# Causal multi-head attention with rotary embedding, gated by a feed-forward branch

A Trainium2 kernel in raw Bass, and a series of changes to it. Each change is traced through the code, then its result is given.

Five engine programs run side by side and are ordered by semaphores whose awaited counts are computed from the batch `b` and the head group `g`. The first phase loops over eight batches: it normalises `x_all`, runs the feed-forward and QKV matmuls, and splits the rotated Q and K into three bf16 parts in `parts`, which has one half per batch parity. SP copies these parts to the DRAM tensor `scratch` with six DMAs per batch and later loads them into the four slots of `QA` and `KA`. The second phase walks 32 head groups with `step(b, g)`, ten score tiles per group, through two rings of three PSUM banks: banks 0 to 2 feed the exponentials, and banks 3 to 5 feed the row maxima of the group two steps ahead. Bank 6 gathers the weighted values, bank 7 serves the transposes and the projection, and `finish` on GpSimd applies the gate and the residual before `store` writes the batch out.

## The inputs

The reference program's inputs, by name, type and shape:

~~~text
L0_attn_x: float32 [8, 512, 128]
L0_attn_w_qkv: float32 [128, 384]
L0_attn_w_proj: float32 [128, 128]
L0_attn_b_proj: float32 [128]
L0_ffn_w_gate: int32 [384, 128]
L0_ffn_w_up: int32 [384, 128]
L0_ffn_w_down: int32 [128, 384]
~~~

## The kernel

This version passes the check below.

~~~python
import concourse.bass as bass
from concourse import mybir
from contextlib import ExitStack
B, S, D = 8, 512, 128
H, DH = 16, 8
HID = 384
P = 128
TB = S // P
NT = B * TB
HC = HID // P
GH = 4
NG = H // GH
GROUPS = B * NG
NPROD = 6
ROWS = NPROD * DH
SHIFT_ROW = 96
PAIRS = ("hml", "hm", "h")
TILES = 10
RING = 3
M_BANK, O_BANK, X_BANK = 3, 6, 7
EPS = 1e-5
MASKED = -1.0e9
def wait(eng, sem, value):
    if isinstance(value, int) and value <= 0:
        return
    eng.wait_ge(sem, value)
def wait_apart(eng, sem, value, met, met_value):
    if not isinstance(value, int):
        value = eng.to_reg(value)
    eng.wait_ge(met, met_value)
    wait(eng, sem, value)
def exists(b, g):
    return not isinstance(b, int) or 0 <= NG * b + g < GROUPS
def attn_ffn_block(nc, x, w_qkv, w_proj, b_proj, w_gate, w_up, w_down,
                   cos_t, sin_t, ident_f, ident_h, mask_h, scratch, out):
    fp32 = mybir.dt.float32
    bf16 = mybir.dt.bfloat16
    i32 = mybir.dt.int32
    ALU = mybir.AluOpType
    ACT = mybir.ActivationFunctionType
    AX = mybir.AxisListType
    SCALE = float(DH) ** -0.5
    x_v = x.rearrange("b (t p) d -> p (b t) d", p=P)
    out_v = out.rearrange("b (t p) d -> p (b t) d", p=P)
    ctx = ExitStack()
    with ctx:
        def sb(name, shape, dt=fp32):
            return ctx.enter_context(nc.sbuf_tensor(name, shape, dt))
        def sem(name):
            return ctx.enter_context(nc.semaphore(name))
        cosT, sinT = sb("cosT", [P, S]), sb("sinT", [P, S])
        idf, idh = sb("idf", [P, P]), sb("idh", [P, P], bf16)
        maskh = sb("maskh", [P, P], bf16)
        wqkv, wqk = sb("wqkv", [P, 3 * D]), sb("wqk", [P, 2, D])
        wp, bias = sb("wp", [P, D]), sb("bias", [P, D])
        wgT, wuT, wdT = sb("wgT", [P, HC, P]), sb("wuT", [P, HC, P]), sb("wdT", [P, HC, P])
        x_all = sb("x_all", [P, NT, D])
        gate_all = sb("gate_all", [P, NT, D])
        v_all = sb("v_all", [P, NT, D])
        stats, t6 = sb("stats", [P, NT, 6]), sb("t6", [P, 4, NT])
        mean, rstd = sb("mean", [P, NT]), sb("rstd", [P, NT])
        xnT = sb("xnT", [P, S])
        thf = sb("thf", [P, S])
        ropc, rops, roped, rest = (sb("ropc", [P, 2, S]), sb("rops", [P, 2, S]),
                                   sb("roped", [P, 2, S]), sb("rest", [P, 2, S]))
        parts = sb("parts", [P, 2, 2, 3, S], bf16)
        QA, KA = sb("QA", [P, NG, GH, S], bf16), sb("KA", [P, NG, GH, S], bf16)
        PT = sb("PT", [P, 2, GH, 1280])
        Vb = sb("Vb", [P, TB, 2, GH, 2, 32])
        rmax, nmax = sb("rmax", [P, 2, GH, TB]), sb("nmax", [P, 3, GH * TB])
        msp, mT = sb("msp", [P, 8, GH * TB], bf16), sb("mT", [3 * GH * TB, 2, P], bf16)
        OS, rl, AN, AT = sb("OS", [P, S]), sb("rl", [P, TB, 8]), sb("AN", [P, TB, D]), sb("AT", [P, S])
        sS, fo = sb("sS", [P, TB, D]), sb("fo", [P, TB, D])
        pt_flat = PT[:, :, :, :].rearrange("p a h c -> p (a h c)")
        xn = pt_flat[:, 0:S].rearrange("p (t d) -> p t d", d=D)
        wi = pt_flat[:, S:S + 3 * HID].bitcast(i32).rearrange("p (w c k) -> p w c k", w=3, c=HC)
        wf = pt_flat[:, S + 3 * HID:S + 6 * HID].rearrange("p (w c k) -> p w c k", w=3, c=HC)
        fo1 = S + 6 * HID
        th, ups, t1, hT = (pt_flat[:, fo1 + i * HC * S:fo1 + (i + 1) * HC * S].rearrange("p (c s) -> p c s", c=HC)
                           for i in range(4))
        bank = [ctx.enter_context(nc.psum_tensor(f"bank{i}", [P, S], fp32)) for i in range(8)]
        consts_in, wi_in, x_in = sem("consts_in"), sem("wi_in"), [sem(f"x_in{i}") for i in range(4)]
        dve_prep, pool_prep = sem("dve_prep"), sem("pool_prep")
        var_ready, std_ready, xn_ready = sem("var_ready"), sem("std_ready"), sem("xn_ready")
        wf_ready, wT_done, wT_ready = sem("wf_ready"), sem("wT_done"), sem("wT_ready")
        tp_done, xnT_ready = sem("tp_done"), sem("xnT_ready")
        gate_done, up_done, th_ready, up_copied, t1_ready, h_ready = (
            sem("gate_done"), sem("up_done"), sem("th_ready"), sem("up_copied"), sem("t1_ready"), sem("h_ready"))
        down_done, thf_ready, g_stored = sem("down_done"), sem("thf_ready"), sem("g_stored")
        q_done, k_done, v_done, v_stored = sem("q_done"), sem("k_done"), sem("v_done"), sem("v_stored")
        q_roped, k_roped, roped_ready = sem("q_roped"), sem("k_roped"), sem("roped_ready")
        hi_ready, rest_ready, mid_ready, lo_ready = (
            sem("hi_ready"), sem("rest_ready"), sem("mid_ready"), sem("lo_ready"))
        parts_written = sem("parts_written")
        aug_in = [sem(f"aug_in{i}") for i in range(NG)]
        shift_in = [sem("shift_in0"), sem("shift_in1")]
        e_done, exp_done, m_done, red_done = sem("e_done"), sem("exp_done"), sem("m_done"), sem("red_done")
        masked, pv_done, o_copied, vb_ready = sem("masked"), sem("pv_done"), sem("o_copied"), sem("vb_ready")
        shift_chain, msp_ready, mt_done, mt_copied = (
            sem("shift_chain"), sem("msp_ready"), sem("mt_done"), sem("mt_copied"))
        tr_done, rl_ready, norm_ready, ant_done, at_copied = (
            sem("tr_done"), sem("rl_ready"), sem("norm_ready"), sem("ant_done"), sem("at_copied"))
        proj_done, s_ready, sg_ready, f_ready, out_written = (
            sem("proj_done"), sem("s_ready"), sem("sg_ready"), sem("f_ready"), sem("out_written"))
        block = ctx.enter_context(nc.Block())
        def at_parity(t, b):
            return t[:, b % 2] if isinstance(b, int) else t[:, bass.ds(b % 2, 1)].rearrange("p o q a s -> p (o q) a s")
        def exp_blocks(k):
            if k < 4:
                return [(0, k, 0)]
            if k < 8:
                return [(0, k - 4, 1), (384, k - 4, 3)]
            return [(0, 2 * (k - 8), 2), (256, 2 * (k - 8) + 1, 2)]
        def max_blocks(k):
            pair, r = divmod(k, 5)
            if r < 2:
                return [(0, 2 * pair + r, 3)]
            if r < 4:
                return [(0, 2 * pair + r - 2, 2), (384, 2 * pair + r - 2, 0)]
            return [(0, 2 * pair, 1), (256, 2 * pair + 1, 1)]
        def freed(b, g, k):
            tile = TILES * (g % NG) + k
            return b * (TILES * NG) + TILES * g + k + (0 if tile == 0 else 1 - RING)
        def ring(g, k):
            return (TILES * (g % NG) + k) % RING
        KEY_COL = {0: 0, 1: 512, 3: 896, 2: 1024}
        def attention_steps(eng, step, tail=lambda: None):
            step(-1, 2)
            tail()
            step(-1, 3)
            for g in range(2 * NG):
                step(g // NG, g % NG)
            with eng.Fori(2, B - 1) as b:
                for g in range(NG):
                    step(b, g)
            for g in range(NG):
                step(B - 1, g)
            for g in range(3):
                step(B, g)
        @block.sync
        def _(sp):
            for i in range(4):
                sp.dma_start(x_all[:, 8 * i:8 * i + 8, :], x_v[:, 8 * i:8 * i + 8, :]).then_inc(x_in[i], 16)
            sp.dma_start(wi[:, 0, :, :], w_gate.rearrange("(c p) k -> p c k", p=P)).then_inc(wi_in, 16)
            sp.dma_start(wi[:, 1, :, :], w_up.rearrange("(c p) k -> p c k", p=P)).then_inc(wi_in, 16)
            sp.dma_start(wi[:, 2, :, :], w_down.rearrange("p (c k) -> p c k", c=HC)).then_inc(wi_in, 16)
            def write_parts(b):
                wait_apart(sp, parts_written, b * 96, wi_in, 48)
                wait_apart(sp, lo_ready, b + 1, wi_in, 48)
                row = 0
                for n, names in enumerate(PAIRS):
                    m = len(names)
                    dst_q = scratch[b, 0, row:row + m * DH].rearrange("(a d) h t -> (d h) a t", a=m)
                    dst_k = scratch[b, 1, row:row + m * DH].rearrange("(a d) h t -> (d h) a t", a=m)
                    sp.dma_start(dst_q, at_parity(parts, b)[:, 0, 0:m, :]).then_inc(parts_written, 16)
                    sp.dma_start(dst_k, at_parity(parts, b)[:, 1, n:n + 1, :].broadcast_to([P, m, S])).then_inc(parts_written, 16)
                    row += m * DH
            write_parts(0)
            with sp.Fori(1, B - 1) as b:
                write_parts(b)
            def load_aug(b, g):
                if not exists(b, g):
                    return
                bb, slot = b + g // NG, g % NG
                first = (slot // 2) * 8 + slot % 2
                wait_apart(sp, e_done, b * (TILES * NG) + TILES * (g - NG + 1), wi_in, 48)
                for side, dst in ((0, QA), (1, KA)):
                    sp.dma_start(dst[0:ROWS, slot, :, :],
                                 scratch[bb, side, :, first:first + 7:2, :]).then_inc(aug_in[slot], 16)
            def step(b, g):
                load_aug(b, g + 3)
                if exists(b, g + 1):
                    gn = g + 1
                    wait_apart(sp, mt_copied, b * NG + gn + 1, wi_in, 48)
                    wait_apart(sp, e_done, b * (TILES * NG) + TILES * (gn - NG + 1), wi_in, 48)
                    for part in range(3):
                        sp.dma_start(QA[SHIFT_ROW + part:SHIFT_ROW + part + 1, gn % NG, :, :].rearrange("o h (i q) -> o (h i) q", q=P),
                                     mT[16 * part:16 * part + 16, gn % 2, :]).then_inc(shift_in[gn % 2], 16)
                if g == 3 and exists(b, 0) and (not isinstance(b, int) or b >= 1):
                    store(b - 1)
            def store(b):
                wait_apart(sp, f_ready, b + 1, wi_in, 48)
                sp.dma_start(out_v[:, bass.ds(b * TB, TB), :], fo[:, :, :]).then_inc(out_written, 16)
            sp.wait_ge(parts_written, 96 * (B - 1))
            sp.wait_ge(pool_prep, 7)
            load_aug(-1, 4)
            def last_parts():
                write_parts(B - 1)
                sp.wait_ge(parts_written, 96 * B)
            attention_steps(sp, step, last_parts)
            store(B - 1)
            wait(sp, out_written, 16 * B)
        @block.gpsimd
        def _(pool):
            nc.gpsimd.memset(QA[:, :, :, :], 0.0).then_inc(pool_prep, 1)
            nc.gpsimd.memset(KA[:, :, :, :], 0.0).then_inc(pool_prep, 1)
            pool.wait_ge(pool_prep, 2)
            nc.gpsimd.memset(KA[SHIFT_ROW:SHIFT_ROW + 3, :, :, :], 1.0).then_inc(pool_prep, 1)
            pool.wait_ge(pool_prep, 3)
            nc.gpsimd.memset(Vb[:, :, :, :, :, :], 0.0).then_inc(pool_prep, 1)
            pool.wait_ge(pool_prep, 4)
            nc.gpsimd.memset(msp[:, 3:8, :], 0.0).then_inc(pool_prep, 1)
            for gl in range(2):
                nc.gpsimd.memset(Vb[:, :, :, :, gl, 16 * gl + DH:16 * gl + 2 * DH], 1.0).then_inc(pool_prep, 1)
            def hidden(b):
                for c in range(HC):
                    wait(pool, t1_ready, b * HC + c + 1)
                    wait(pool, up_copied, b * HC + c + 1)
                    if c == 0:
                        wait(pool, down_done, b)
                    nc.gpsimd.tensor_tensor(hT[:, c, :], t1[:, c, :], ups[:, c, :], ALU.mult).then_inc(h_ready, 1)
            def low_parts(b):
                wait(pool, mid_ready, b + 1)
                nc.gpsimd.tensor_tensor(at_parity(parts, b)[:, :, 2, :], rest[:, :, :],
                                        at_parity(parts, b)[:, :, 1, :],
                                        ALU.subtract).then_inc(lo_ready, 1)
            hidden(0)
            hidden(1)
            low_parts(0)
            with pool.Fori(2, B) as b:
                hidden(b)
                low_parts(b - 1)
            def tail():
                low_parts(B - 1)
            def shift_parts(b, g):
                wait_apart(pool, mt_done, b * NG + g, pool_prep, 7)
                wait_apart(pool, red_done, b * (TILES * NG) + TILES * (g + 1), pool_prep, 7)
                flat = rmax[:, g % 2, :, :].rearrange("p h i -> p (h i)")
                for stage in range(5):
                    if stage == 0:
                        ins = nc.gpsimd.tensor_scalar(nmax[:, 0, :], flat, -1.0, None, ALU.mult)
                    elif stage == 1:
                        ins = nc.gpsimd.tensor_copy(msp[:, 0, :], nmax[:, 0, :])
                    elif stage == 2:
                        ins = nc.gpsimd.tensor_tensor(nmax[:, 1, :], nmax[:, 0, :], msp[:, 0, :], ALU.subtract)
                    elif stage == 3:
                        ins = nc.gpsimd.tensor_copy(msp[:, 1, :], nmax[:, 1, :])
                    else:
                        ins = nc.gpsimd.tensor_tensor(msp[:, 2, :], nmax[:, 1, :], msp[:, 1, :], ALU.subtract)
                    if stage < 4:
                        ins.then_inc(shift_chain, 1)
                        wait_apart(pool, shift_chain, b * (4 * NG) + 4 * g + stage + 1, pool_prep, 7)
                    else:
                        ins.then_inc(msp_ready, 1)
            def step(b, g):
                if g % 2 == 0 and exists(b, g):
                    half = g // 2
                    wait(pool, pv_done, b * (4 * NG) + 4 * (g - 2))
                    wait(pool, v_stored, B)
                    wait(pool, pool_prep, 7)
                    for gl in range(2):
                        src = v_all[:, bass.ds(b * TB, TB), :].rearrange(
                            "p t (f c a d) -> p t f c a d", f=2, c=GH, a=2)[:, :, half, :, gl, :]
                        nc.gpsimd.tensor_copy(Vb[:, :, half, :, gl, 16 * gl:16 * gl + DH], src).then_inc(vb_ready, 1)
                if exists(b, g):
                    par = g % 2
                    for j, after in ((0, 4), (1, 8), (3, 8), (2, 10)):
                        wait_apart(pool, exp_done, b * (TILES * NG) + TILES * g + after, pool_prep, 7)
                        blk = PT[:, par, :, KEY_COL[j]:KEY_COL[j] + P]
                        nc.gpsimd.affine_select(out=blk, in_=blk, compare_op=ALU.is_ge, fill=0.0, base=0,
                                                pattern=[[0, GH], [1, P]],
                                                channel_multiplier=-1).then_inc(masked, 1)
                if exists(b, g + 2):
                    shift_parts(b, g + 2)
                if g == 3 and (not isinstance(b, int) or 1 <= b < B):
                    finish(b - 1)
            def finish(b):
                wait(pool, s_ready, b + 1)
                pool.wait_ge(g_stored, B)
                wait(pool, out_written, b * 16)
                nc.gpsimd.tensor_tensor(sS[:, :, :], sS[:, :, :], gate_all[:, bass.ds(b * TB, TB), :],
                                        ALU.mult).then_inc(sg_ready, 1)
                wait(pool, sg_ready, b + 1)
                nc.gpsimd.tensor_tensor(fo[:, :, :], sS[:, :, :], x_all[:, bass.ds(b * TB, TB), :],
                                        ALU.add).then_inc(f_ready, 1)
            attention_steps(pool, step, tail)
            finish(B - 1)
        @block.scalar
        def _(act):
            for dst, src in ((idf[:, :], ident_f), (wqkv[:, :], w_qkv), (wp[:, :], w_proj),
                             (bias[:, :], b_proj.rearrange("(o d) -> o d", o=1).broadcast_to([P, D])),
                             (cosT[:, :], cos_t), (sinT[:, :], sin_t), (idh[:, :], ident_h),
                             (maskh[:, :], mask_h)):
                act.dma_start(dst, src).then_inc(consts_in, 16)
            act.wait_ge(var_ready, 1)
            nc.scalar.activation(rstd[:, :], rstd[:, :], ACT.Sqrt).then_inc(std_ready, 1)
            for w, dst in enumerate((wgT, wuT, wdT)):
                act.wait_ge(wT_done, w + 1)
                nc.scalar.activation(dst[:, :, :].rearrange("p c k -> p (c k)"), bank[2 + w][:, 0:HID],
                                     ACT.Copy, scale=0.5 if w == 2 else 1.0).then_inc(wT_ready, 1)
            def normed(b):
                wait(act, tp_done, b + 1)
                wait(act, v_done, b)
                nc.scalar.activation(xnT[:, :], bank[0][:, :], ACT.Copy).then_inc(xnT_ready, 1)
            def outer_tanh(b):
                wait(act, down_done, b + 1)
                wait(act, g_stored, b)
                nc.scalar.activation(thf[:, :], bank[1][:, :], ACT.Tanh, scale=0.5).then_inc(thf_ready, 1)
            def chunk(b, c):
                wait(act, gate_done, b * HC + c + 1)
                wait(act, t1_ready, (b - 1) * HC + c + 1)
                nc.scalar.activation(th[:, c, :], bank[2 + 2 * c][:, :], ACT.Tanh, scale=0.5).then_inc(th_ready, 1)
                wait(act, up_done, b * HC + c + 1)
                wait(act, h_ready, (b - 1) * HC + c + 1)
                nc.scalar.activation(ups[:, c, :], bank[3 + 2 * c][:, :], ACT.Copy).then_inc(up_copied, 1)
            def high_parts(b):
                wait(act, roped_ready, b + 1)
                wait(act, parts_written, (b - 1) * 96)
                nc.scalar.activation(at_parity(parts, b)[:, :, 0, :], roped[:, :, :], ACT.Copy).then_inc(hi_ready, 1)
            def mid_parts(b):
                wait(act, rest_ready, b + 1)
                nc.scalar.activation(at_parity(parts, b)[:, :, 1, :], rest[:, :, :], ACT.Copy).then_inc(mid_ready, 1)
            def store_v(b):
                wait(act, v_done, b + 1)
                nc.scalar.activation(v_all[:, bass.ds(b * TB, TB), :].rearrange("p t d -> p (t d)"),
                                     bank[4][:, :], ACT.Copy).then_inc(v_stored, 1)
            def batch(b, first):
                normed(b)
                if not first:
                    outer_tanh(b - 1)
                chunk(b, 0)
                if not first:
                    high_parts(b - 1)
                chunk(b, 1)
                if not first:
                    mid_parts(b - 1)
                chunk(b, 2)
                store_v(b)
            batch(0, True)
            batch(1, False)
            batch(2, False)
            with act.Fori(3, B) as b:
                batch(b, False)
            def tail():
                high_parts(B - 1)
                mid_parts(B - 1)
                outer_tanh(B - 1)
            def copy_shift(b, g):
                wait(act, mt_done, b * NG + g + 1)
                wait(act, shift_in[g % 2], b * 96 + 48 * ((g - 2) // 2 + 1))
                nc.scalar.activation(mT[:, g % 2, :], bank[X_BANK][0:3 * GH * TB, 0:P // 2].bitcast(bf16),
                                     ACT.Copy).then_inc(mt_copied, 1)
            def copy_o(b, half):
                wait(act, pv_done, b * (4 * NG) + 8 * half + 8)
                wait(act, tr_done, b * 2 + half)
                nc.scalar.activation(OS[:, :], bank[O_BANK][:, :], ACT.Copy).then_inc(o_copied, 1)
            def step(b, g):
                for k in range(TILES):
                    if exists(b, g):
                        n = b * (TILES * NG) + TILES * g + k
                        wait(act, e_done, n + 1)
                        if k == 0:
                            wait(act, pv_done, b * (4 * NG) + 4 * (g - 1))
                        src = bank[ring(g, k)][:, :]
                        if k < 4:
                            dst = PT[:, g % 2, k, 0:512]
                        elif k < 8:
                            dst = PT[:, g % 2, k - 4, 512:1024]
                        else:
                            dst = PT[:, g % 2, 2 * (k - 8):2 * (k - 8) + 2, 1024:1280]
                            src = src.rearrange("p (h q) -> p h q", h=2)
                        nc.scalar.activation(dst, src, ACT.Exp, scale=SCALE).then_inc(exp_done, 1)
                    if k == 4 and exists(b, g + 1):
                        copy_shift(b, g + 1)
                    if k == 7 and g == 2 and (not isinstance(b, int) or b >= 1):
                        wait(act, ant_done, b)
                        wait(act, proj_done, b - 1)
                        nc.scalar.activation(AT[:, :], bank[X_BANK][:, :], ACT.Copy).then_inc(at_copied, 1)
                if g == 0 and (not isinstance(b, int) or b >= 1):
                    copy_o(b - 1, 1)
                if g == 2 and exists(b, g) and (not isinstance(b, int) or b >= 0):
                    copy_o(b, 0)
            attention_steps(act, step, tail)
        @block.vector
        def _(dve):
            for i in range(4):
                dve.wait_ge(x_in[i], 16)
                with dve.Fori(2 * i, 2 * i + 2) as b:
                    for u in range(TB):
                        nc.vector.bn_stats(stats[:, b * TB + u, :], x_all[:, b * TB + u, :]).then_inc(dve_prep, 1)
            dve.wait_ge(dve_prep, NT)
            n = [NT]
            def link(ins):
                n[0] += 1
                ins.then_inc(dve_prep, 1)
                dve.wait_ge(dve_prep, n[0])
            me, se, mo, so = (stats[:, :, i] for i in (1, 2, 4, 5))
            link(nc.vector.tensor_tensor(t6[:, 0, :], me, mo, ALU.add))
            link(nc.vector.tensor_tensor(t6[:, 1, :], me, mo, ALU.subtract))
            link(nc.vector.tensor_tensor(t6[:, 2, :], se, so, ALU.add))
            link(nc.vector.tensor_scalar(mean[:, :], t6[:, 0, :], 0.5, None, ALU.mult))
            link(nc.vector.tensor_tensor(t6[:, 3, :], t6[:, 1, :], t6[:, 1, :], ALU.mult))
            link(nc.vector.tensor_scalar(t6[:, 2, :], t6[:, 2, :], 1.0 / D, EPS, ALU.mult, ALU.add))
            nc.vector.scalar_tensor_tensor(out=rstd[:, :], in0=t6[:, 3, :], scalar=0.25, in1=t6[:, 2, :],
                                           op0=ALU.mult, op1=ALU.add).then_inc(var_ready, 1)
            dve.wait_ge(wi_in, 48)
            for w in range(3):
                nc.vector.tensor_scalar(wf[:, w, :, :], wi[:, w, :, :], 1.0 / 127.0, None,
                                        ALU.mult).then_inc(wf_ready, 1)
            dve.wait_ge(consts_in, 8 * 16)
            for i in range(2):
                nc.vector.tensor_copy(wqk[:, i, :].rearrange("p (d h) -> p d h", d=DH),
                                      wqkv[:, i * D:(i + 1) * D].rearrange("p (h d) -> p d h", d=DH)
                                      ).then_inc(wf_ready, 1)
            link(nc.vector.tensor_scalar(wp[:, :], wp[:, :], 0.5, None, ALU.mult))
            link(nc.vector.tensor_scalar(bias[:, :], bias[:, :], 0.5, None, ALU.mult))
            dve.wait_ge(std_ready, 1)
            link(nc.vector.reciprocal(rstd[:, :], rstd[:, :]))
            def normalise_in(b):
                wait(dve, tp_done, b)
                for u in range(TB):
                    last = nc.vector.tensor_scalar(xn[:, u, :], x_all[:, b * TB + u, :],
                                                   mean[:, bass.ds(b * TB + u, 1)],
                                                   rstd[:, bass.ds(b * TB + u, 1)], ALU.subtract, ALU.mult)
                last.then_inc(xn_ready, 1)
            def outer_gate(b):
                wait(dve, thf_ready, b + 1)
                nc.vector.scalar_tensor_tensor(out=gate_all[:, bass.ds(b * TB, TB), :].rearrange("p t d -> p (t d)"),
                                               in0=thf[:, :], scalar=1.0, in1=bank[1][:, :],
                                               op0=ALU.add, op1=ALU.mult).then_inc(g_stored, 1)
            def gate(b, c):
                wait(dve, th_ready, b * HC + c + 1)
                wait(dve, h_ready, (b - 1) * HC + c + 1)
                nc.vector.scalar_tensor_tensor(out=t1[:, c, :], in0=th[:, c, :], scalar=1.0, in1=bank[2 + 2 * c][:, :],
                                               op0=ALU.add, op1=ALU.mult).then_inc(t1_ready, 1)
            def rest_of(b):
                wait(dve, hi_ready, b + 1)
                wait(dve, lo_ready, b)
                nc.vector.tensor_tensor(rest[:, :, :], roped[:, :, :], at_parity(parts, b)[:, :, 0, :],
                                        ALU.subtract).then_inc(rest_ready, 1)
            def rope(b):
                for i, (done, roped_sem) in enumerate(((q_done, q_roped), (k_done, k_roped))):
                    wait(dve, done, b + 1)
                    if i == 0:
                        wait(dve, roped_ready, b)
                    nc.vector.tensor_tensor(ropc[:, i, :], bank[2 + i][:, :], cosT[:, :],
                                            ALU.mult).then_inc(roped_sem, 1)
                    nc.vector.tensor_tensor(rops[0:64, i, :], bank[2 + i][64:128, :], sinT[64:128, :],
                                            ALU.mult).then_inc(roped_sem, 1)
                    nc.vector.tensor_tensor(rops[64:128, i, :], bank[2 + i][0:64, :], sinT[0:64, :],
                                            ALU.mult).then_inc(roped_sem, 1)
                wait(dve, q_roped, b * 3 + 3)
                wait(dve, k_roped, b * 3 + 3)
                wait(dve, rest_ready, b)
                nc.vector.tensor_tensor(roped[:, :, :], ropc[:, :, :], rops[:, :, :],
                                        ALU.add).then_inc(roped_ready, 1)
            def batch(b, first, last=False):
                if not first:
                    outer_gate(b - 1)
                if not last:
                    normalise_in(b + 1)
                gate(b, 0)
                if not first:
                    rest_of(b - 1)
                gate(b, 1)
                gate(b, 2)
                rope(b)
            normalise_in(0)
            batch(0, True)
            batch(1, False)
            with dve.Fori(2, B - 1) as b:
                batch(b, False)
            batch(B - 1, False, True)
            def tail():
                rest_of(B - 1)
                outer_gate(B - 1)
            def normalise(b, half):
                wait(dve, tr_done, b * 2 + half + 1)
                v = bank[X_BANK][:, :].rearrange("p (t e w) -> p t e w", t=TB, w=2 * DH)
                nc.vector.reciprocal(rl[:, :, :], v[:, :, :, DH]).then_inc(rl_ready, 1)
                wait(dve, rl_ready, b * 2 + half + 1)
                wait(dve, ant_done, b)
                nc.vector.tensor_tensor(AN[:, :, 64 * half:64 * half + 64].rearrange("p t (e d) -> p t e d", d=DH),
                                        v[:, :, :, 0:DH],
                                        rl[:, :, :].rearrange("p t (e o) -> p t e o", o=1).broadcast_to([P, TB, 8, DH]),
                                        ALU.mult).then_inc(norm_ready, 1)
            def projected(b):
                wait(dve, proj_done, b + 1)
                wait(dve, f_ready, b)
                nc.vector.tensor_tensor(sS[:, :, :], bank[X_BANK][:, :].rearrange("p (t d) -> p t d", t=TB),
                                        bias[:, :].rearrange("p (o d) -> p o d", o=1).broadcast_to([P, TB, D]),
                                        ALU.add).then_inc(s_ready, 1)
            def step(b, g):
                later = not isinstance(b, int)
                for k in range(TILES):
                    if exists(b, g + 2):
                        n = b * (TILES * NG) + TILES * (g + 2) + k
                        wait(dve, m_done, n + 1)
                        if k == 0:
                            wait(dve, msp_ready, b * NG + g + 1)
                        src = bank[M_BANK + ring(g + 2, k)]
                        blocks = max_blocks(k)
                        if blocks[0][2] == 1:
                            last = nc.vector.tensor_reduce(rmax[:, g % 2, blocks[0][1]:blocks[0][1] + 2, 1],
                                                           src[:, :].rearrange("p (h q) -> p h q", h=2), AX.X, ALU.max)
                        else:
                            for col, h, i in blocks:
                                last = nc.vector.tensor_reduce(rmax[:, g % 2, h, i:i + 1], src[:, col:col + P * (i + 1)],
                                                               AX.X, ALU.max)
                        last.then_inc(red_done, 1)
                    if k == 6 and g == 1 and (later or b >= 1):
                        normalise(b - 1, 1)
                    if k == 6 and g == 3 and exists(b, g):
                        normalise(b, 0)
                    if k == 9 and g == 2 and (later or b >= 1):
                        projected(b - 1)
            attention_steps(dve, step, tail)
        @block.tensor
        def _(pe):
            pe.wait_ge(consts_in, 8 * 16)
            pe.wait_ge(wf_ready, 3)
            for w in range(3):
                for c in range(HC):
                    last = nc.tensor.transpose(bank[2 + w][:, c * P:(c + 1) * P], wf[:, w, c, :], idf[:, :])
                last.then_inc(wT_done, 1)
            pe.wait_ge(wT_ready, 3)
            pe.wait_ge(wf_ready, 5)
            def transpose_in(b):
                wait(pe, xn_ready, b + 1)
                wait(pe, xnT_ready, b)
                for u in range(TB):
                    last = nc.tensor.transpose(bank[0][:, u * P:(u + 1) * P], xn[:, u, :], idf[:, :])
                last.then_inc(tp_done, 1)
            def down(b):
                wait(pe, h_ready, (b + 1) * HC)
                wait(pe, g_stored, b)
                for u in range(TB):
                    for c in range(HC):
                        last = nc.tensor.matmul(bank[1][:, u * P:(u + 1) * P], hT[:, c, u * P:(u + 1) * P],
                                                wdT[:, c, :], start=(c == 0), stop=(c == HC - 1))
                last.then_inc(down_done, 1)
            def products(b):
                wait(pe, xnT_ready, b + 1)
                free_gate = ((q_roped, b * 3), (v_stored, b), (t1_ready, b * HC))
                free_up = ((k_roped, b * 3), (up_copied, (b - 1) * HC + 2), (up_copied, b * HC))
                for c in range(HC):
                    wait(pe, *free_gate[c])
                    nc.tensor.matmul(bank[2 + 2 * c][:, :], wgT[:, c, :], xnT[:, :], start=True,
                                     stop=True).then_inc(gate_done, 1)
                    wait(pe, *free_up[c])
                    nc.tensor.matmul(bank[3 + 2 * c][:, :], wuT[:, c, :], xnT[:, :], start=True,
                                     stop=True).then_inc(up_done, 1)
                wait(pe, t1_ready, b * HC + 1)
                nc.tensor.matmul(bank[2][:, :], wqk[:, 0, :], xnT[:, :], start=True, stop=True).then_inc(q_done, 1)
                wait(pe, up_copied, b * HC + 1)
                nc.tensor.matmul(bank[3][:, :], wqk[:, 1, :], xnT[:, :], start=True, stop=True).then_inc(k_done, 1)
                wait(pe, t1_ready, b * HC + 2)
                for u in range(TB):
                    last = nc.tensor.matmul(bank[4][:, u * P:(u + 1) * P], xnT[:, u * P:(u + 1) * P],
                                            wqkv[:, 2 * D:3 * D], start=True, stop=True)
                last.then_inc(v_done, 1)
            transpose_in(0)
            products(0)
            transpose_in(1)
            down(0)
            products(1)
            with pe.Fori(2, B) as b:
                transpose_in(b)
                down(b - 1)
                products(b)
            def tail():
                down(B - 1)
            def exp_tile(b, g, k):
                wait(pe, exp_done, freed(b, g, k))
                if k == 0:
                    wait(pe, shift_in[g % 2], b * 96 + 48 * (g // 2 + 1))
                for col, h, j in exp_blocks(k):
                    last = nc.tensor.matmul(bank[ring(g, k)][:, col:col + S - P * j],
                                            KA[:, g, h, P * j:P * (j + 1)], QA[:, g, h, P * j:S],
                                            start=True, stop=True)
                last.then_inc(e_done, 1)
            def max_tile(b, g, k):
                wait(pe, red_done, freed(b, g, k))
                slot = g % NG
                if k == 0:
                    wait(pe, aug_in[slot], (b + g // NG) * 32 + 32)
                for col, h, i in max_blocks(k):
                    dst = bank[M_BANK + ring(g, k)]
                    nc.tensor.matmul(dst[:, col:col + P * (i + 1)], QA[0:SHIFT_ROW, slot, h, P * i:P * (i + 1)],
                                     KA[0:SHIFT_ROW, slot, h, 0:P * (i + 1)], start=True, stop=False)
                    last = nc.tensor.matmul(dst[:, col + P * i:col + P * (i + 1)], idh[:, :], maskh[:, :],
                                            start=False, stop=True)
                last.then_inc(m_done, 1)
            def values(b, g, piece):
                j = (0, 1, 3, 2)[piece]
                gg = g % NG
                half, gl = gg // 2, gg % 2
                wait(pe, masked, b * (4 * NG) + 4 * g + piece + 1)
                if piece == 0 and gl == 0:
                    halves = b * 2 + g // 2
                    wait(pe, vb_ready, halves * 2 + 2)
                    wait(pe, o_copied, halves)
                for c in range(GH):
                    last = nc.tensor.matmul(bank[O_BANK][32 * c:32 * c + 32, P * j:S], Vb[:, j, half, c, gl, :],
                                            PT[:, gg % 2, c, KEY_COL[j]:KEY_COL[j] + S - P * j],
                                            start=(gl == 0 and piece == 0), stop=(gl == 1 and piece == 3))
                last.then_inc(pv_done, 1)
            def transpose_shift(b, g):
                wait(pe, msp_ready, b * NG + g + 1)
                before = {1: (norm_ready, b * 2 - 1), 2: (mt_copied, b * NG + g), 3: (norm_ready, b * 2),
                          4: (s_ready, b)}[g]
                wait(pe, *before)
                nc.tensor.transpose(bank[X_BANK][:, 0:P // 2].bitcast(bf16),
                                    msp[:, :, :].rearrange("p a m -> p (a m)"), idh[:, :]).then_inc(mt_done, 1)
            def transpose_sums(b, half):
                wait(pe, o_copied, b * 2 + half + 1)
                if exists(b, NG):
                    wait(pe, mt_copied, b * NG + 2 * half + 5)
                elif half == 0:
                    wait(pe, s_ready, b)
                else:
                    wait(pe, norm_ready, b * 2 + 1)
                for u in range(TB):
                    last = nc.tensor.transpose(bank[X_BANK][:, u * P:(u + 1) * P], OS[:, u * P:(u + 1) * P], idf[:, :])
                last.then_inc(tr_done, 1)
            def transpose_back(b):
                wait(pe, norm_ready, b * 2 + 2)
                if exists(b, NG):
                    wait(pe, mt_copied, b * NG + 8)
                for u in range(TB):
                    last = nc.tensor.transpose(bank[X_BANK][:, u * P:(u + 1) * P], AN[:, u, :], idf[:, :])
                last.then_inc(ant_done, 1)
            def project(b):
                wait(pe, at_copied, b + 1)
                for u in range(TB):
                    last = nc.tensor.matmul(bank[X_BANK][:, u * P:(u + 1) * P], AT[:, u * P:(u + 1) * P], wp[:, :],
                                            start=True, stop=True)
                last.then_inc(proj_done, 1)
            def step(b, g):
                later = not isinstance(b, int)
                for k in range(TILES):
                    if exists(b, g):
                        exp_tile(b, g, k)
                    if exists(b, g + 2):
                        max_tile(b, g + 2, k)
                    if k in (1, 3, 4, 7) and exists(b, g - 1):
                        values(b, g - 1, (1, 3, 4, 7).index(k))
                    if k == 3 and exists(b, g + 1):
                        transpose_shift(b, g + 1)
                    if k == 6 and g == 1 and (later or b >= 1):
                        transpose_sums(b - 1, 1)
                    if k == 6 and g == 3 and exists(b, g):
                        transpose_sums(b, 0)
                    if k == 6 and g == 2 and (later or b >= 1):
                        transpose_back(b - 1)
                    if k == 9 and g == 2 and (later or b >= 1):
                        project(b - 1)
            pe.wait_ge(k_roped, 3 * B)
            pe.wait_ge(q_roped, 3 * B)
            pe.wait_ge(v_stored, B)
            pe.wait_ge(t1_ready, HC * B)
            pe.wait_ge(up_copied, HC * B)
            pe.wait_ge(pool_prep, 7)
            attention_steps(pe, step, tail)
def kernel(L0_attn_x, L0_attn_w_qkv, L0_attn_w_proj, L0_attn_b_proj, L0_ffn_w_gate, L0_ffn_w_up, L0_ffn_w_down):
    import numpy as np
    import ml_dtypes
    import concourse.bacc as bacc
    from concourse.bass_utils import run_bass_kernel_spmd as run
    freq = (1.0 / np.float32(10000.0) ** (np.arange(0, DH, 2, dtype=np.float32) / np.float32(DH))).astype(np.float32)
    angle = np.arange(S, dtype=np.float32)[None, :] * np.repeat(np.tile(freq, 2), H)[:, None]
    cos = np.cos(angle).astype(np.float32)
    sin = np.sin(angle).astype(np.float32)
    sin[P // 2:] *= np.float32(-1.0)
    rows = np.arange(P)
    consts = {
        "cos_t": cos, "sin_t": sin,
        "ident_f": np.eye(P, dtype=np.float32), "ident_h": np.eye(P, dtype=np.float32).astype(ml_dtypes.bfloat16),
        "mask_h": np.where(rows[None, :] > rows[:, None], MASKED, 0.0).astype(ml_dtypes.bfloat16),
    }
    arrays = {"x": L0_attn_x, "w_qkv": L0_attn_w_qkv, "w_proj": L0_attn_w_proj, "b_proj": L0_attn_b_proj,
              "w_gate": L0_ffn_w_gate, "w_up": L0_ffn_w_up, "w_down": L0_ffn_w_down, **consts}
    arrays = {f"in_{k}": np.ascontiguousarray(a) for k, a in arrays.items()}
    nc = bacc.Bacc("TRN2", target_bir_lowering=False, num_devices=1)
    args = [nc.dram_tensor(k, a.shape, mybir.dt.from_np(a.dtype), kind="ExternalInput").ap()
            for k, a in arrays.items()]
    scratch = nc.dram_tensor("scratch", (B, 2, ROWS, H, S), mybir.dt.bfloat16, kind="Internal").ap()
    out = nc.dram_tensor("out_y", (B, S, D), mybir.dt.float32, kind="ExternalOutput").ap()
    attn_ffn_block(nc, *args, scratch, out)
    r = run(nc, [arrays], core_ids=[0])
    return r.results[0]["out_y"]
~~~

## The check

Each version is built for the chip and then run in the instruction-level simulator with its race detector on. The run must end, and the outputs must be finite and agree with the reference within bounds. A version can fail by a data race (a PSUM bank conflict among them), a semaphore race, a deadlock, NaN or inf, wrong values, a read of memory that it has not written, or a refusal by the build. The simulator fills memory that was never written with NaN and refuses most reads of bytes that still belong to an earlier tile.

## Change 1, to the kernel above

~~~diff
--- before.py
+++ after.py
@@ -145,7 +145,6 @@
             sp.dma_start(wi[:, 1, :, :], w_up.rearrange("(c p) k -> p c k", p=P)).then_inc(wi_in, 16)
             sp.dma_start(wi[:, 2, :, :], w_down.rearrange("p (c k) -> p c k", c=HC)).then_inc(wi_in, 16)
             def write_parts(b):
-                wait_apart(sp, parts_written, b * 96, wi_in, 48)
                 wait_apart(sp, lo_ready, b + 1, wi_in, 48)
                 row = 0
                 for n, names in enumerate(PAIRS):
@@ -155,8 +154,7 @@
                     sp.dma_start(dst_q, at_parity(parts, b)[:, 0, 0:m, :]).then_inc(parts_written, 16)
                     sp.dma_start(dst_k, at_parity(parts, b)[:, 1, n:n + 1, :].broadcast_to([P, m, S])).then_inc(parts_written, 16)
                     row += m * DH
-            write_parts(0)
-            with sp.Fori(1, B - 1) as b:
+            with sp.Fori(0, B - 1) as b:
                 write_parts(b)
             def load_aug(b, g):
                 if not exists(b, g):
@@ -328,8 +326,7 @@
                 store_v(b)
             batch(0, True)
             batch(1, False)
-            batch(2, False)
-            with act.Fori(3, B) as b:
+            with act.Fori(2, B) as b:
                 batch(b, False)
             def tail():
                 high_parts(B - 1)
~~~

The change drops the `parts_written` wait from `write_parts`, and folds the unrolled first `write_parts` call and the unrolled `batch(2, False)` on the scalar engine into their loops. Two things are to be checked: whether the `parts_written` count awaited in `high_parts` proves that the reads of the `parts` half it overwrites have finished, and whether the folded iterations' register-valued waits keep the unrolled calls' order.

`write_parts(b)` issues six DMAs that each add 16 to `parts_written`, so a batch is worth 96. They read half `b % 2` of `parts`. With the wait gone, `lo_ready` is the one awaited count that grows with the batch, so `write_parts(1)` can issue while the reads of half 0 by `write_parts(0)` are in flight. `high_parts(2)` rewrites half 0 after `wait(act, parts_written, (b - 1) * 96)`, a wait for 96.

The Trainium skill (DMA: Bandwidth & Descriptors) states that a 128-partition DMA runs on 16 engines, each posting +1 for its own share, and that DMAs in flight on one semaphore fill each other's count. One engine at 4, two at 7 and thirteen at 6 make 96. The engine at 4 still owes batch 0's fifth DMA, which reads the high part of Q that `high_parts(2)` overwrites.

The folds keep their order. At `b` = 0 SP awaits `lo_ready` at 1, and at `b` = 2 `high_parts(1)` awaits 0, which is met at once. The awaited 96 can be met by batch 0 or partly by batch 1.

Verdict: it fails with a semaphore race.

Result: the version failed with a semaphore race.

~~~text
SemaphoreRace: Activation (I-4888) waits for semaphore $136 parts_written >= 96, which can be met by SP (I-80) (incremented it to 16), SP (I-91) (incremented it to 32), SP (I-96) (incremented it to 48), SP (I-107) (incremented it to 64), SP (I-112) (incremented it to 80), SP (I-123) (incremented it to 96) and also by SP (I-80) (incremented it to 112), SP (I-91) (incremented it to 128), SP (I-96) (incremented it to 144), SP (I-107) (incremented it to 160), SP (I-112) (incremented it to 176), SP (I-123) (incremented it to 192): on hardware the wait may pass after either.
~~~

## Change 2, to the kernel above

~~~diff
--- before.py
+++ after.py
@@ -174,20 +174,24 @@
                     wait_apart(sp, mt_copied, b * NG + gn + 1, wi_in, 48)
                     wait_apart(sp, e_done, b * (TILES * NG) + TILES * (gn - NG + 1), wi_in, 48)
                     for part in range(3):
-                        sp.dma_start(QA[SHIFT_ROW + part:SHIFT_ROW + part + 1, gn % NG, :, :].rearrange("o h (i q) -> o (h i) q", q=P),
+                        sp.dma_start(QA[SHIFT_ROW + part:SHIFT_ROW + part + 1, gn % NG, :, :]
+                                     .rearrange("o h (i q) -> o (h i) q", q=P),
                                      mT[16 * part:16 * part + 16, gn % 2, :]).then_inc(shift_in[gn % 2], 16)
-                if g == 3 and exists(b, 0) and (not isinstance(b, int) or b >= 1):
-                    store(b - 1)
+                if isinstance(b, int) and b == 0 and g == 0:
+                    sp.wait_ge(parts_written, 96 * B)
+                if g == 0 and (not isinstance(b, int) or b >= 2):
+                    store(b - 2)
             def store(b):
                 wait_apart(sp, f_ready, b + 1, wi_in, 48)
                 sp.dma_start(out_v[:, bass.ds(b * TB, TB), :], fo[:, :, :]).then_inc(out_written, 16)
-            sp.wait_ge(parts_written, 96 * (B - 1))
+            write_parts(0)
+            sp.wait_ge(parts_written, 96)
             sp.wait_ge(pool_prep, 7)
-            load_aug(-1, 4)
-            def last_parts():
-                write_parts(B - 1)
-                sp.wait_ge(parts_written, 96 * B)
-            attention_steps(sp, step, last_parts)
+            for g in range(3):
+                load_aug(0, g)
+            with sp.Fori(1, B - 1) as b:
+                write_parts(b)
+            attention_steps(sp, step, lambda: write_parts(B - 1))
             store(B - 1)
             wait(sp, out_written, 16 * B)
         @block.gpsimd
~~~

The change loads groups before the remaining `write_parts` calls, moves the full `parts_written` wait into `step`, and issues `store(b - 2)` at group 0. Two things are to be checked: whether `load_aug` fills each `QA` and `KA` slot once per group, so that `aug_in` matches the counts in `max_tile`, and whether the moved `store` calls write each batch once and satisfy the `out_written` waits in `finish`.

`load_aug(0, g)` fills slots 0 to 2 from `scratch[0]`. Then `step(-1, 2)` and `step(-1, 3)` call `load_aug(-1, 5)` and `load_aug(-1, 6)`, where `bb` is 0 and `slot` is 1 and 2. These two slots are filled twice, and their `aug_in` counts run 32 ahead of `max_tile`. The stores are sound: `store(b - 2)` for `b` = 2 to 8 covers batches 0 to 6, `store(B - 1)` covers batch 7, and `finish(b)` asks for the `b * 16` of the stores before it.

A third place comes earlier in SP's program. The `write_parts(0)` and `sp.Fori(1, B - 1)` above `load_aug` are untouched, so seven batches, 672 counts, are issued before the new `write_parts(0)` sends six more DMAs into `scratch[0]`. The following `sp.wait_ge(parts_written, 96)` was met long before, since `write_parts(6)` had awaited 576.

`load_aug(0, 0)` therefore reads `scratch[0]` while those six writes may still be open. A shared queue does not order one DMA's write before another's read. This read precedes the double fills, so it is met first.

Verdict: it fails with a data race.

Result: the version failed with a data race.

~~~text
RaceCondition: Single-core race (core 0)
READ(scratch) without proper synchronization with prior op WRITE(scratch) that updates parts_written to 688, but this READ only waited on parts_written >= 576. Both are SDMA packets (numbered per (queue, engine) ring, over the whole run, in the order their producers registered them): prior is packets on HWDGE queue of SP (qSPDynamicHW) engines 0,1,2,3,4,5,6,7,8,9,10,11,12,13,14,15 (#49 on engine 0); current is packets on HWDGE queue of SP (qSPDynamicHW) engines 0,1,2,3,4,5,6,7,8,9,10,11,12,13,14,15 (#55 on engine 0): the two DMAs spray these bytes over their engines differently (or the simulat [cut]
[cut]
~~~

## Change 3, to the kernel above

~~~diff
--- before.py
+++ after.py
@@ -155,8 +155,7 @@
                     sp.dma_start(dst_q, at_parity(parts, b)[:, 0, 0:m, :]).then_inc(parts_written, 16)
                     sp.dma_start(dst_k, at_parity(parts, b)[:, 1, n:n + 1, :].broadcast_to([P, m, S])).then_inc(parts_written, 16)
                     row += m * DH
-            write_parts(0)
-            with sp.Fori(1, B - 1) as b:
+            with sp.Fori(0, B - 1) as b:
                 write_parts(b)
             def load_aug(b, g):
                 if not exists(b, g):
@@ -223,8 +222,8 @@
             def tail():
                 low_parts(B - 1)
             def shift_parts(b, g):
-                wait_apart(pool, mt_done, b * NG + g, pool_prep, 7)
                 wait_apart(pool, red_done, b * (TILES * NG) + TILES * (g + 1), pool_prep, 7)
+                wait(pool, mt_done, b * NG + g)
                 flat = rmax[:, g % 2, :, :].rearrange("p h i -> p (h i)")
                 for stage in range(5):
                     if stage == 0:
@@ -266,7 +265,6 @@
                     finish(b - 1)
             def finish(b):
                 wait(pool, s_ready, b + 1)
-                pool.wait_ge(g_stored, B)
                 wait(pool, out_written, b * 16)
                 nc.gpsimd.tensor_tensor(sS[:, :, :], sS[:, :, :], gate_all[:, bass.ds(b * TB, TB), :],
                                         ALU.mult).then_inc(sg_ready, 1)
@@ -328,8 +326,7 @@
                 store_v(b)
             batch(0, True)
             batch(1, False)
-            batch(2, False)
-            with act.Fori(3, B) as b:
+            with act.Fori(2, B) as b:
                 batch(b, False)
             def tail():
                 high_parts(B - 1)
~~~

The change folds unrolled `write_parts` and `batch` calls into loops, reorders the two waits in `shift_parts`, and removes the `g_stored` wait from `finish`. Two things are to be checked: whether the remaining waits order every `gate_all` write ahead of its read in `finish`, and whether `shift_parts` still waits for the reads of `msp` and the writes of `rmax` it depends on.

`outer_gate` writes `gate_all` for batches 0 to 6 inside the vector engine's `batch` calls 1 to 7, and for batch 7 in its `tail()`, which follows `step(-1, 2)`. `finish(b)` waits for `s_ready` at `b + 1`. The first increment comes from `projected(0)` in `step(1, 2)` on the same engine, with several groups of `tensor_reduce` in between. The Trainium skill (VectorE: DVE Perf Modes) warns that a vector op directly behind another can see its output stale, and states that one vector op in between removes this. The vector queue is strict FIFO, so a finished `projected(0)`, many ops later, stands behind all eight writes.

In `shift_parts`, for group number G = 4b + g, `red_done` is awaited at 10(G + 1). That covers the reductions of all ten tiles of every group up to G, so `rmax` is complete. `mt_done` at G means that each earlier group's transpose has read `msp`. Both waits still precede stage 0, so their mutual order is immaterial.

In the folded loops `b * 96` is 0 at `b` = 0 and `high_parts(1)` asks for 0. Both are met at once, and each later `write_parts` still follows the 96 counts of every earlier batch.

Verdict: it passes the check.

Result: the version passed the check.

## Change 4, on top of change 3

~~~diff
--- before.py
+++ after.py
@@ -145,7 +145,6 @@
             sp.dma_start(wi[:, 1, :, :], w_up.rearrange("(c p) k -> p c k", p=P)).then_inc(wi_in, 16)
             sp.dma_start(wi[:, 2, :, :], w_down.rearrange("p (c k) -> p c k", c=HC)).then_inc(wi_in, 16)
             def write_parts(b):
-                wait_apart(sp, parts_written, b * 96, wi_in, 48)
                 wait_apart(sp, lo_ready, b + 1, wi_in, 48)
                 row = 0
                 for n, names in enumerate(PAIRS):
@@ -265,6 +264,7 @@
                     finish(b - 1)
             def finish(b):
                 wait(pool, s_ready, b + 1)
+                pool.wait_ge(g_stored, B)
                 wait(pool, out_written, b * 16)
                 nc.gpsimd.tensor_tensor(sS[:, :, :], sS[:, :, :], gate_all[:, bass.ds(b * TB, TB), :],
                                         ALU.mult).then_inc(sg_ready, 1)
~~~

The change drops the `parts_written` wait from `write_parts` and puts a wait for `g_stored` to reach `B` into `finish`. Two things are to be checked: whether the `g_stored` wait can be met at the first `finish` call, and whether the `parts_written` count awaited in `high_parts` proves that the reads of the `parts` half it overwrites have finished.

`finish(0)` runs in GpSimd's `step(1, 3)`. `g_stored` rises once per `outer_gate`: seven times in the vector engine's `batch` calls, and an eighth time in its `tail()`. The eighth needs `outer_tanh(7)`, which needs `down(7)`, which needs `h_ready` at 24. GpSimd supplies that in `hidden(7)`, inside `pool.Fori(2, B)` and ahead of its attention steps. The wait for `B` = 8 can be met.

`write_parts(b)` sends six DMAs from half `b % 2` of `parts`, and now waits for `lo_ready` and the fixed `wi_in` count alone. `mid_parts(1)`, in the scalar engine's iteration `b` = 2, lets `low_parts(1)` raise `lo_ready` to 2, so SP can issue batch 1 with batch 0's reads of half 0 still open. In iteration 3 `high_parts(2)` awaits `parts_written` at 96 and overwrites half 0.

Each of 16 DMA engines posts +1 per DMA when its own share is done. Two engines with seven done make up for one with four when the others have six, and the sum is 96 while that engine's fifth read, of Q's high part, is open. The count cannot tell batch 0 from batch 1.

Verdict: it fails with a semaphore race.

Result: the version failed with a semaphore race.

~~~text
SemaphoreRace: Activation (I-4872) waits for semaphore $136 parts_written >= 96, which can be met by SP (I-80) (incremented it to 16), SP (I-91) (incremented it to 32), SP (I-96) (incremented it to 48), SP (I-107) (incremented it to 64), SP (I-112) (incremented it to 80), SP (I-123) (incremented it to 96) and also by SP (I-80) (incremented it to 112), SP (I-91) (incremented it to 128), SP (I-96) (incremented it to 144), SP (I-107) (incremented it to 160), SP (I-112) (incremented it to 176), SP (I-123) (incremented it to 192): on hardware the wait may pass after either.
~~~

## Change 5, to the kernel above

~~~diff
--- before.py
+++ after.py
@@ -64,7 +64,7 @@
         ropc, rops, roped, rest = (sb("ropc", [P, 2, S]), sb("rops", [P, 2, S]),
                                    sb("roped", [P, 2, S]), sb("rest", [P, 2, S]))
         parts = sb("parts", [P, 2, 2, 3, S], bf16)
-        QA, KA = sb("QA", [P, NG, GH, S], bf16), sb("KA", [P, NG, GH, S], bf16)
+        QA, QH, KA = (sb(name, [P, NG, GH, S], bf16) for name in ("QA", "QH", "KA"))
         PT = sb("PT", [P, 2, GH, 1280])
         Vb = sb("Vb", [P, TB, 2, GH, 2, 32])
         rmax, nmax = sb("rmax", [P, 2, GH, TB]), sb("nmax", [P, 3, GH * TB])
@@ -79,7 +79,7 @@
         th, ups, t1, hT = (pt_flat[:, fo1 + i * HC * S:fo1 + (i + 1) * HC * S].rearrange("p (c s) -> p c s", c=HC)
                            for i in range(4))
         bank = [ctx.enter_context(nc.psum_tensor(f"bank{i}", [P, S], fp32)) for i in range(8)]
-        consts_in, wi_in, x_in = sem("consts_in"), sem("wi_in"), [sem(f"x_in{i}") for i in range(4)]
+        idf_in, consts_in, wi_in, x_in = sem("idf_in"), sem("consts_in"), sem("wi_in"), [sem(f"x_in{i}") for i in range(4)]
         dve_prep, pool_prep = sem("dve_prep"), sem("pool_prep")
         var_ready, std_ready, xn_ready = sem("var_ready"), sem("std_ready"), sem("xn_ready")
         wf_ready, wT_done, wT_ready = sem("wf_ready"), sem("wT_done"), sem("wT_ready")
@@ -91,7 +91,7 @@
         q_roped, k_roped, roped_ready = sem("q_roped"), sem("k_roped"), sem("roped_ready")
         hi_ready, rest_ready, mid_ready, lo_ready = (
             sem("hi_ready"), sem("rest_ready"), sem("mid_ready"), sem("lo_ready"))
-        parts_written = sem("parts_written")
+        parts_written, fixed_in, zeros_in = sem("parts_written"), sem("fixed_in"), sem("zeros_in")
         aug_in = [sem(f"aug_in{i}") for i in range(NG)]
         shift_in = [sem("shift_in0"), sem("shift_in1")]
         e_done, exp_done, m_done, red_done = sem("e_done"), sem("exp_done"), sem("m_done"), sem("red_done")
@@ -118,11 +118,13 @@
             if r < 4:
                 return [(0, 2 * pair + r - 2, 2), (384, 2 * pair + r - 2, 0)]
             return [(0, 2 * pair, 1), (256, 2 * pair + 1, 1)]
+        in_ring = [t % RING for t in range(TILES * NG - 1)] + [1]
+        def ring(g, k):
+            return in_ring[TILES * (g % NG) + k]
         def freed(b, g, k):
             tile = TILES * (g % NG) + k
-            return b * (TILES * NG) + TILES * g + k + (0 if tile == 0 else 1 - RING)
-        def ring(g, k):
-            return (TILES * (g % NG) + k) % RING
+            back = next(d for d in range(1, TILES * NG) if in_ring[tile - d] == in_ring[tile])
+            return b * (TILES * NG) + TILES * g + k + 1 - back
         KEY_COL = {0: 0, 1: 512, 3: 896, 2: 1024}
         def attention_steps(eng, step, tail=lambda: None):
             step(-1, 2)
~~~

The change allocates `QH` and three semaphores, assigns the last tile of each `in_ring` cycle to bank offset 1, and makes `freed` search `in_ring` for the previous user. Two things are to be checked: whether the SBUF buffers fit in a partition with `QH` added, and whether `freed` names the last earlier tile in the same bank, including across the cycle's wrap.

The printed `sb` buffers take 190,144 bytes per partition, and `QH` adds 4 × 4 × 512 × 2 = 16,384, which makes 206,528. The Trainium skill (SBUF — State Buffer) gives about 208 KiB usable on trn2, or 212,992 bytes, so the buffers fit. The semaphores rise from 65 to 68, against the 256 on the core, of which some are reserved.

`in_ring` is `t % RING` for tiles 0 to 38 and 1 for tile 39. With n the running tile number, `freed` returns n + 1 - `back`, a count that includes tile n - `back`. Tiles 3 to 38 find `back` = 3, and tile 39 finds tile 37 at 2. At the wrap the negative index reads the end of the list: tile 0 finds tile 36 at 4, tile 1 finds tile 39 at 2, and tile 2 finds tile 38 at 4.

`exp_done` and `red_done` rise once per tile in tile order, so each count names the bank's previous user. In the first cycle tiles 0 to 2 give -3, 0 and -1, which `wait` drops. Matmuls, exponentials and reductions all index their bank through `ring`, so writer and reader agree.

Verdict: it passes the check.

Result: the version passed the check.
